# A change to a kernel

A Trainium2 kernel in raw Bass. Each change is traced through the code before it is run; then its result is given, and at the end why.

## The inputs

The reference program's inputs, by name, type and shape:

~~~text
x: float32 [50000, 128]
src: int32 [25000]
dst: int32 [25000]
edge_attr_32: float32 [25000, 32]
node_vec: float32 [50000]
L0_gnn_mW1: float32 [290, 128]
L0_gnn_mb1: float32 [128]
L0_gnn_mW2: float32 [128, 128]
L0_gnn_mb2: float32 [128]
L0_gnn_uW1: float32 [257, 128]
L0_gnn_ub1: float32 [128]
L0_gnn_uW2: float32 [128, 128]
L0_gnn_ub2: float32 [128]
L0_gnn_ln_gamma: float32 [128]
L0_gnn_ln_beta: float32 [128]
~~~

## The kernel

This version passes the check below.

~~~python
from contextlib import ExitStack
import concourse.bass as bass
from concourse import mybir
P = 128
H = 128
EDGE_DIM = 32
NODES = 50000
EDGES = 25000
EPS = 1e-5
E_TILES = 4
E_STEP = E_TILES * P
EDGE_STEPS = -(-EDGES // E_STEP)
EDGES_PAD = EDGE_STEPS * E_STEP
N_TILES = 8
N_STEP = N_TILES * P
NODE_STEPS = -(-NODES // N_STEP)
NODES_PAD = NODE_STEPS * N_STEP
DUMMY = NODES_PAD
TABLE_ROWS = NODES_PAD + P
ROW = 1 + H
FEAT = 1 + EDGE_DIM + 1
SRC_ROW = 1 + EDGE_DIM + ROW
RING = 4
NEAR = 1024
EDGES_AHEAD, X_AHEAD = 3, 4
PIECES = 2
SCATTER_LAG = 5
NODE_LAG = 6
X_ON_VECTOR = 3
X_TILES_AT = (4, 6, 8)[:X_ON_VECTOR]
X_EARLY = 2
N_PARTS = 9 * N_TILES
PART_GROUPS = 1 + -(-NODE_STEPS // N_TILES)
MAGIC = 0x5F3759DF
C_IDENT, C_LOWER, C_DUMMY, C_PLACE = 0, P, 2 * P, 2 * P + 1
EDGE_COLS = EDGES_PAD // P
C_COLS = C_PLACE + EDGE_COLS
WHOLE, EDGES_ONLY, NODES_ONLY = "whole", "edges", "nodes"
def wait(eng, semaphore, count):
    if isinstance(count, int) and count <= 0:
        return
    eng.wait_ge(semaphore, count)
def wait_apart(eng, semaphore, count, passed):
    if isinstance(count, int) and count <= 0:
        return
    eng.wait_ge(semaphore, count)
    eng.sem_inc(passed, 1)
class Step:
    def __init__(self, n, phase, quarter):
        self.n = n
        self.slot = phase % RING
        self.fills4 = quarter + phase // RING
        self.half = phase % 2
        self.fills2 = 2 * quarter + phase // 2
class Iteration:
    def __init__(self, mode, phase, quarter):
        self.mode = mode
        self.phase, self.quarter = phase, quarter
        self.n = RING * quarter + phase
        self.edges, self.nodes = mode != NODES_ONLY, mode != EDGES_ONLY
        self.lag = NODE_LAG if mode == WHOLE else 2
    def _step(self, shift, steps, present):
        n = self.n + shift
        if not present or (isinstance(n, int) and not 0 <= n < steps):
            return None
        return Step(n, self.phase + shift, self.quarter)
    def edge(self, shift):
        return self._step(shift, EDGE_STEPS, self.edges)
    def node(self, shift):
        return self._step(shift - self.lag, NODE_STEPS, self.nodes)
    def clearing(self, shift):
        return self._step(shift, NODE_STEPS, self.edges)
    def edges_upto(self, shift):
        if not self.edges:
            return EDGE_STEPS
        n = self.n + shift + 1
        return min(max(n, 0), EDGE_STEPS) if isinstance(n, int) else n
    def nodes_upto(self, shift):
        if not self.nodes:
            return 0
        n = self.n - self.lag + shift + 1
        return min(max(n, 0), NODE_STEPS) if isinstance(n, int) else n
    def stats_before(self):
        return self.n + (EDGE_STEPS if self.mode == NODES_ONLY else 0)
PIPELINES = {WHOLE: (NODE_LAG + 4, EDGE_STEPS - 2, NODE_STEPS + NODE_LAG + 3),
             EDGES_ONLY: (SCATTER_LAG + 4, EDGE_STEPS - 2, EDGE_STEPS + SCATTER_LAG),
             NODES_ONLY: (8, NODE_STEPS - 1, NODE_STEPS + 5)}
def run_pipeline(eng, mode, body):
    first, last, total = PIPELINES[mode]
    first = -(-first // RING)
    last = last // RING
    for n in range(first * RING):
        body(Iteration(mode, n % RING, n // RING))
    with eng.Fori(first, last) as quarter:
        for phase in range(RING):
            body(Iteration(mode, phase, quarter))
    for n in range(last * RING, total):
        body(Iteration(mode, n % RING, n // RING))
def gnn_layer(nc, rows, ends, dst_place, attr, node_vec, mW1, mb1, mW2, mb2, uW1, ub1, uW2, ub2,
              gamma, beta, consts, out):
    f32, bf16, i32 = mybir.dt.float32, mybir.dt.bfloat16, mybir.dt.int32
    ALU, ACT, AX = mybir.AluOpType, mybir.ActivationFunctionType, mybir.AxisListType
    ends_v = ends.rearrange("(s p t) c -> s p (t c)", p=P, t=E_TILES)
    dst_v = dst_place.rearrange("(s n) -> s n", n=E_STEP)
    attr_v = attr.rearrange("(s p t) f -> s p t f", p=P, t=E_TILES)
    rows_v = rows.rearrange("(s p j) f -> s p j f", p=P, j=N_TILES)
    out_v = out.rearrange("(s p j) f -> s p j f", p=P, j=N_TILES)
    table = nc.dram_tensor("table", (TABLE_ROWS, H), f32, kind="Internal").ap()
    table_v = table[0:NODES_PAD, :].rearrange("(s p j) f -> s p j f", p=P, j=N_TILES)
    ctx = ExitStack()
    with ctx:
        def sb(name, shape, dt=f32):
            return ctx.enter_context(nc.sbuf_tensor(name, shape, dt))
        def pb(name, shape, dt=f32):
            return ctx.enter_context(nc.psum_tensor(name, shape, dt))
        def sem(name):
            return ctx.enter_context(nc.semaphore(name))
        const = sb("const_sb", [P, C_COLS])
        ident, lower = const[:, C_IDENT:C_IDENT + P], const[:, C_LOWER:C_LOWER + P]
        dummy_row, place = const[:, C_DUMMY:C_DUMMY + 1], const[:, C_PLACE:C_PLACE + EDGE_COLS]
        ident_b = sb("ident_b", [P, P], bf16)
        w_src, w_dst, w_feat = sb("w_src", [P, H]), sb("w_dst", [P, H]), sb("w_feat", [FEAT, H])
        w_node, w_agg, w_msg, w_msg_t = sb("w_node", [P, H]), sb("w_agg", [P, H]), sb("w_msg", [P, H]), sb("w_msg_t", [P, H])
        w_fold, w_out = sb("w_fold", [P, H]), sb("w_out", [P, H])
        mb1_col, ub1_col, mb2_col, w_coord_col = (sb(n, [P, 1]) for n in ("mb1_col", "ub1_col", "mb2_col", "w_coord_col"))
        gamma_b, beta_b = sb("gamma_b", [P, 1, H]), sb("beta_b", [P, 1, H])
        bias_rest = sb("bias_rest", [1, 2, 3, H])
        bias_part = sb("bias_part", [1, 2, 3, H], bf16)
        bias_rows = sb("bias_rows", [96, 2, H], bf16)
        ones_rows = sb("ones_rows", [96, P], bf16)
        coord = sb("coord", [P, NODE_STEPS, N_TILES])
        coord_rest = sb("coord_rest", [P, NODE_STEPS, N_TILES])
        coord_part = sb("coord_part", [P, NODE_STEPS, N_TILES, 3, 3], bf16)
        wc_part = sb("wc_part", [P, 3], bf16)
        wc_rest = sb("wc_rest", [P, 3])
        wc_cols = sb("wc_cols", [P, N_TILES, N_TILES, 3, 3], bf16)
        wc_rows = sb("wc_rows", [N_PARTS, N_TILES, H], bf16)
        coord_t = sb("coord_t", [N_PARTS, NODE_STEPS, P], bf16)
        zeros = sb("zeros", [P, N_TILES, H])
        dst_all = sb("dst_all", [P, EDGE_COLS], i32)
        off_place, off_square = sb("off_place", [P, EDGE_COLS]), sb("off_square", [P, EDGE_COLS])
        off_most, off_max, near = sb("off_most", [P, 1]), sb("off_max", [1, 1]), sb("near", [1, 1], i32)
        end_idx = [sb(f"end_idx{b}", [P, E_TILES, 2], i32) for b in range(RING)]
        dst_row = [sb(f"dst_row{b}", [P, E_STEP], i32) for b in range(RING)]
        src_in = [sb(f"src_in{b}", [P, E_TILES, SRC_ROW]) for b in range(RING)]
        dst_in = [sb(f"dst_in{b}", [P, E_TILES, ROW]) for b in range(RING)]
        ends_norm = [sb(f"ends_norm{b}", [P, 2 * E_TILES, H]) for b in range(2)]
        ends_t, feat_t = sb("ends_t", [P, 2 * E_STEP]), sb("feat_t", [FEAT, E_STEP])
        hidden_e, msg, sums = sb("hidden_e", [P, E_STEP]), sb("msg", [P, E_STEP]), [sb(f"sums{b}", [P, E_TILES, H]) for b in range(RING)]
        equal = [sb(f"equal{b}", [P, E_TILES, P]) for b in range(RING)]
        upto, own_off = sb("upto", [P, E_TILES]), sb("own_off", [P, E_TILES])
        row_off = sb("row_off", [P, E_TILES])
        table_row = [sb(f"table_row{b}", [P, E_TILES], i32) for b in range(RING)]
        x_in = [sb(f"x_in{b}", [P, N_TILES, ROW]) for b in range(RING)]
        agg_in = [sb(f"agg_in{b}", [P, N_TILES, H]) for b in range(2)]
        x_norm = [sb(f"x_norm{b}", [P, N_TILES, H]) for b in range(2)]
        x_beta = [sb(f"x_beta{b}", [P, N_TILES, H]) for b in range(2)]
        h_t = [sb(f"h_t{b}", [P, N_STEP]) for b in range(2)]
        hidden_n = sb("hidden_n", [P, N_STEP])
        y_norm = [sb(f"y_norm{b}", [P, N_TILES, H]) for b in range(2)]
        scaled = sb("scaled", [P, N_TILES, H])
        y_out = [sb(f"y_out{b}", [P, N_TILES, H]) for b in range(2)]
        NS = 3 * N_TILES
        stats = sb("stats", [P, NS, 6])
        s_add, s_sub, s_m2, s_m2s, s_sq, var = (
            sb(n, [P, NS]) for n in ("s_add", "s_sub", "s_m2", "s_m2s", "s_sq", "var"))
        guess, halley, root_a, root_b, root_c, root_d, newton_a, newton_b = (
            sb(n, [P, NS]) for n in ("guess", "halley", "root_a", "root_b", "root_c", "root_d", "newton_a", "newton_b"))
        rstd = [sb(f"rstd{b}", [P, NS]) for b in range(RING)]
        minus = [sb(f"minus{b}", [P, NS]) for b in range(RING)]
        ps_t = pb("ps_t", [P, N_STEP])
        ps_hid = pb("ps_hid", [P, N_STEP])
        ps_upd = pb("ps_upd", [P, N_STEP])
        ps_e = pb("ps_e", [P, E_STEP])
        ps_f = pb("ps_f", [P, E_STEP])
        sp_passed, pool_passed = sem("sp_passed"), sem("pool_passed")
        consts_loaded, weights_loaded = sem("consts_loaded"), sem("weights_loaded")
        zeros_made, dummies_cleared = sem("zeros_made"), sem("dummies_cleared")
        cleared = [sem(f"cleared{b}") for b in range(RING)]
        near_known = sem("near_known")
        off_most_ready, off_row_ready = sem("off_most_ready"), sem("off_row_ready")
        weights_multiplied, weights_copied = sem("weights_multiplied"), sem("weights_copied")
        setup_ops, setup_ready, bias_spread = sem("setup_ops"), sem("setup_ready"), sem("bias_spread")
        parts_ready, parts_transposed, parts_copied = sem("parts_ready"), sem("parts_transposed"), sem("parts_copied")
        edge_loaded = [sem(f"edge_loaded{b}") for b in range(RING)]
        gathered = [sem(f"gathered{b}") for b in range(RING)]
        x_loaded = [sem(f"x_loaded{b}") for b in range(RING)]
        agg_loaded = [sem(f"agg_loaded{b}") for b in range(2)]
        stored = [sem(f"stored{b}") for b in range(2)]
        feat_joined, ends_norm_ready = sem("feat_joined"), sem("ends_norm_ready")
        ends_transposed, ends_copied = sem("ends_transposed"), sem("ends_copied")
        hidden_e_summed, hidden_e_ready = sem("hidden_e_summed"), sem("hidden_e_ready")
        msg_summed, msg_ready = sem("msg_summed"), sem("msg_ready")
        equal_ready, rows_ready, row_ops = sem("equal_ready"), sem("rows_ready"), sem("row_ops")
        sums_summed, sums_ready = sem("sums_summed"), sem("sums_ready")
        scattered = sem("scattered")
        x_beta_ready, x_norm_ready, x_norm_rest_ready = sem("x_beta_ready"), sem("x_norm_ready"), sem("x_norm_rest_ready")
        x_transposed, x_copied = sem("x_transposed"), sem("x_copied")
        hidden_n_summed, hidden_n_ready = sem("hidden_n_summed"), sem("hidden_n_ready")
        update_summed, y_norm_ready = sem("update_summed"), sem("y_norm_ready")
        scaled_ready, out_ready = sem("scaled_ready"), sem("out_ready")
        stat_ops, rstd_ready = sem("stat_ops"), sem("rstd_ready")
        block = ctx.enter_context(nc.Block())
        def near_flag(eng):
            eng.wait_ge(near_known, 1)
            return eng.value_load(near[0:1, 0:1], min_val=0, max_val=1)
        N_WEIGHTS = 16
        @block.sync
        def _(sp):
            sp.dma_start(dst_all[:, :], dst_place.rearrange("(p j) -> p j", p=P)).then_inc(consts_loaded, 16)
            sp.dma_start(const[:, :], consts).then_inc(consts_loaded, 16)
            def transfer(dst, source, done):
                each = N_TILES // PIECES
                for piece in range(PIECES):
                    part = slice(piece * each, (piece + 1) * each)
                    sp.dma_start(dst[:, part, :], source[:, part, :]).then_inc(done, 16)
            def load_edges(s):
                b = s.slot
                wait_apart(sp, gathered[b], s.fills4 * 32 * E_TILES, sp_passed)
                wait_apart(sp, rows_ready, s.n - RING + 1, sp_passed)
                wait_apart(sp, ends_transposed, s.n - RING + 1, sp_passed)
                sp.dma_start(end_idx[b][:, :, :].rearrange("p t c -> p (t c)"), ends_v[s.n]).then_inc(edge_loaded[b], 16)
                sp.dma_start(dst_row[b][:, :], dst_v[bass.ds(s.n, 1), :].broadcast_to([P, E_STEP])).then_inc(edge_loaded[b], 16)
                sp.dma_start(src_in[b][:, :, 1:1 + EDGE_DIM], attr_v[s.n]).then_inc(edge_loaded[b], 16)
            def load_nodes(k):
                b = k.slot
                wait_apart(sp, x_norm_ready, k.n - RING + 1, sp_passed)
                wait_apart(sp, x_norm_rest_ready, k.n - RING + 1, sp_passed)
                wait_apart(sp, x_beta_ready, k.n - RING + 1, sp_passed)
                transfer(x_in[b], rows_v[k.n], x_loaded[b])
            def clear(block):
                wait_apart(sp, cleared[block.slot], 16 * PIECES * block.fills4, sp_passed)
                transfer(table_v[block.n], zeros, cleared[block.slot])
            def body(it):
                if it.mode == EDGES_ONLY and isinstance(it.n, int) and it.n == 0:
                    with sp.Fori(0, NODE_STEPS // RING) as quarter:
                        for phase in range(RING):
                            clear(Step(RING * quarter + phase, phase, quarter))
                    for n in range(NODE_STEPS // RING * RING, NODE_STEPS):
                        clear(Step(n, n % RING, n // RING))
                if it.mode == WHOLE and (block := it.clearing(0)):
                    clear(block)
                if k := it.node(0):
                    b = k.half
                    reach = k.n + 2 if it.mode == WHOLE else EDGE_STEPS
                    wait_apart(sp, scattered, 16 * E_TILES * (min(reach, EDGE_STEPS) if isinstance(reach, int) else reach), sp_passed)
                    wait_apart(sp, hidden_n_summed, k.n - 1, sp_passed)
                    transfer(agg_in[b], table_v[k.n], agg_loaded[b])
                if k := it.node(-3):
                    b = k.half
                    wait_apart(sp, out_ready, k.n + 1, sp_passed)
                    transfer(out_v[k.n], y_out[b], stored[b])
                if (k := it.node(3)) and not (isinstance(k.n, int) and k.n < X_AHEAD):
                    load_nodes(k)
                if (s := it.edge(2)) and not (isinstance(s.n, int) and s.n < EDGES_AHEAD):
                    load_edges(s)
            for n in range(EDGES_AHEAD):
                load_edges(Step(n, n, 0))
            sp.wait_ge(zeros_made, 1)
            sp.dma_start(table[DUMMY:TABLE_ROWS, :], zeros[:, 0, :]).then_inc(dummies_cleared, 16)
            for n in range(X_AHEAD):
                load_nodes(Step(n, n, 0))
            flag = near_flag(sp)
            with sp.If(flag > 0):
                run_pipeline(sp, WHOLE, body)
            with sp.Else():
                run_pipeline(sp, EDGES_ONLY, body)
                run_pipeline(sp, NODES_ONLY, body)
            for b in range(2):
                sp.wait_ge(stored[b], 16 * PIECES * ((NODE_STEPS + 1 - b) // 2))
        @block.gpsimd
        def _(pool):
            nc.gpsimd.memset(zeros[:, :, :], 0.0).then_inc(zeros_made, 1)
            def gather(s, t, side, dst):
                nc.gpsimd.indirect_dma_start(
                    out=dst, out_offset=None, in_=rows,
                    in_offset=bass.IndirectOffsetOnAxis(ap=end_idx[s.slot][:, t, side:side + 1], axis=0),
                ).then_inc(gathered[s.slot], 16)
            def body(it):
                new, old = it.edge(0), it.edge(-SCATTER_LAG)
                if new:
                    wait_apart(pool, edge_loaded[new.slot], (new.fills4 + 1) * 48, pool_passed)
                    wait_apart(pool, ends_norm_ready, new.n - RING + 1, pool_passed)
                    wait_apart(pool, ends_transposed, new.n - RING + 1, pool_passed)
                for t in range(E_TILES):
                    if old:
                        if t == 0:
                            wait_apart(pool, sums_ready, old.n + 1, pool_passed)
                            wait_apart(pool, rows_ready, old.n + 1, pool_passed)
                            if isinstance(old.n, int) and old.n == 0:
                                pool.wait_ge(dummies_cleared, 16)
                            if it.mode == WHOLE:
                                if near_clear := it.clearing(1 - SCATTER_LAG):
                                    wait_apart(pool, cleared[near_clear.slot], 16 * PIECES * (near_clear.fills4 + 1), pool_passed)
                                if isinstance(old.n, int) and old.n == 0:
                                    pool.wait_ge(cleared[0], 16 * PIECES)
                            elif isinstance(old.n, int) and old.n == 0:
                                for b in range(RING):
                                    pool.wait_ge(cleared[b], 16 * PIECES * len(range(b, NODE_STEPS, RING)))
                        wait_apart(pool, scattered, 16 * (E_TILES * old.n + t), pool_passed)
                        nc.gpsimd.indirect_dma_start(
                            out=table, out_offset=bass.IndirectOffsetOnAxis(ap=table_row[old.slot][:, t:t + 1], axis=0),
                            in_=sums[old.slot][:, t, :], in_offset=None, compute_op=ALU.add,
                        ).then_inc(scattered, 16)
                    if new:
                        gather(new, t, 0, src_in[new.slot][:, t, 1 + EDGE_DIM:SRC_ROW])
                        gather(new, t, 1, dst_in[new.slot][:, t, :])
            flag = near_flag(pool)
            with pool.If(flag > 0):
                run_pipeline(pool, WHOLE, body)
            with pool.Else():
                run_pipeline(pool, EDGES_ONLY, body)
            pool.wait_ge(scattered, 16 * E_TILES * EDGE_STEPS)
        @block.tensor
        def _(pe):
            def cols(t):
                return slice(t * P, (t + 1) * P)
            pe.wait_ge(consts_loaded, 32)
            pe.wait_ge(off_most_ready, 1)
            nc.tensor.transpose(ps_f[0:1, 0:P], off_most[:, :], ident).then_inc(off_row_ready, 1)
            pe.wait_ge(weights_loaded, 16 * N_WEIGHTS)
            nc.tensor.transpose(ps_e[:, 0:P], w_msg[:, :], ident).then_inc(weights_multiplied, 1)
            pe.wait_ge(weights_copied, 1)
            nc.tensor.matmul(ps_hid[:, 0:P], w_msg_t[:, :], w_agg[:, :], start=True, stop=True)
            nc.tensor.matmul(ps_upd[0:1, 0:P], mb2_col[:, :], w_agg[:, :], start=True, stop=True).then_inc(weights_multiplied, 1)
            pe.wait_ge(parts_ready, 1)
            for g in range(PART_GROUPS):
                if g >= 2:
                    pe.wait_ge(parts_copied, g - 1)
                bank = (ps_t[0:N_PARTS, 0:E_STEP] if g % 2 == 0 else ps_t[0:N_PARTS, E_STEP:N_STEP]).bitcast(bf16)
                for j in range(N_TILES):
                    if g == 0:
                        last = nc.tensor.transpose(bank[:, cols(j)], wc_cols[:, j, :, :, :].rearrange("p j a w -> p (j a w)"), ident_b[:, :])
                    elif (k := (g - 1) * N_TILES + j) < NODE_STEPS:
                        last = nc.tensor.transpose(bank[:, cols(j)], coord_part[:, k, :, :, :].rearrange("p j a w -> p (j a w)"), ident_b[:, :])
                last.then_inc(parts_transposed, 1)
            pe.wait_ge(parts_copied, PART_GROUPS)
            pe.wait_ge(setup_ready, 1)
            pe.wait_ge(bias_spread, 1)
            def body(it):
                nxt, k, own, e, old = it.node(1), it.node(0), it.edge(-1), it.edge(-2), it.edge(-3)
                if k:
                    pe.wait_ge(x_copied, k.n + 1)
                    wait(pe, hidden_n_ready, k.n)
                    pe.wait_ge(agg_loaded[k.half], 16 * PIECES * (k.fills2 + 1))
                    for j in range(N_TILES):
                        if j % E_TILES == 0:
                            bank = slice(j * P, j * P + E_STEP)
                            nc.tensor.matmul(ps_hid[:, bank], w_node[:, :], h_t[k.half][:, bank], start=True, stop=False)
                        nc.tensor.matmul(ps_hid[:, cols(j)], wc_rows[:, j, :], coord_t[:, k.n, :], start=False, stop=False)
                        last = nc.tensor.matmul(ps_hid[:, cols(j)], agg_in[k.half][:, j, :], ident, is_transpose=True,
                                                start=False, stop=j % E_TILES == E_TILES - 1)
                    last.then_inc(hidden_n_summed, 1)
                if old:
                    pe.wait_ge(msg_ready, old.n + 1)
                    pe.wait_ge(equal_ready, old.n + 1)
                    wait(pe, ends_copied, it.edges_upto(-2))
                    for t in range(E_TILES):
                        last = nc.tensor.matmul(ps_f[:, cols(t)], equal[old.slot][:, t, :], msg[:, cols(t)], start=True, stop=True)
                    last.then_inc(sums_summed, 1)
                if e:
                    pe.wait_ge(ends_copied, e.n + 1)
                    wait(pe, msg_ready, e.n)
                    nc.tensor.matmul(ps_e[:, :], w_src[:, :], ends_t[:, 0:E_STEP], start=True, stop=False)
                    nc.tensor.matmul(ps_e[:, :], w_dst[:, :], ends_t[:, E_STEP:], start=False, stop=False)
                    nc.tensor.matmul(ps_e[:, :], w_feat[:, :], feat_t[:, :], start=False, stop=True).then_inc(hidden_e_summed, 1)
                if nxt:
                    pe.wait_ge(x_norm_ready, nxt.n + 1)
                    pe.wait_ge(x_norm_rest_ready, nxt.n + 1)
                    wait(pe, x_copied, nxt.n)
                    wait(pe, ends_copied, it.edges_upto(-2))
                    for j in range(N_TILES):
                        last = nc.tensor.transpose(ps_t[:, cols(j)], x_norm[nxt.half][:, j, :], ident)
                    last.then_inc(x_transposed, 1)
                if k:
                    pe.wait_ge(hidden_n_ready, k.n + 1)
                    for j in range(N_TILES):
                        if j % E_TILES == 0:
                            wait(pe, y_norm_ready, 2 * k.n - 1 + j // E_TILES)
                        nc.tensor.matmul(ps_upd[:, cols(j)], ones_rows[:, :], bias_rows[:, 1, :], start=True, stop=False)
                        nc.tensor.matmul(ps_upd[:, cols(j)], hidden_n[:, cols(j)], w_out[:, :], start=False, stop=False)
                        last = nc.tensor.matmul(ps_upd[:, cols(j)], h_t[k.half][:, cols(j)], ident, is_transpose=True, start=False, stop=True)
                        if j % E_TILES == E_TILES - 1:
                            last.then_inc(update_summed, 1)
                if e:
                    pe.wait_ge(hidden_e_ready, e.n + 1)
                    for t in range(E_TILES):
                        nc.tensor.matmul(ps_e[:, cols(t)], ones_rows[:, :], bias_rows[:, 0, :], start=True, stop=False)
                        last = nc.tensor.matmul(ps_e[:, cols(t)], hidden_e[:, cols(t)], w_fold[:, :], start=False, stop=True)
                    last.then_inc(msg_summed, 1)
                if own:
                    pe.wait_ge(ends_norm_ready, own.n + 1)
                    wait(pe, ends_copied, own.n)
                    wait(pe, x_copied, it.nodes_upto(1))
                    for t in range(2 * E_TILES):
                        nc.tensor.transpose(ps_t[:, cols(t)], ends_norm[own.half][:, t, :], ident)
                    pe.wait_ge(edge_loaded[own.slot], (own.fills4 + 1) * 48)
                    pe.wait_ge(gathered[own.slot], (own.fills4 + 1) * 32 * E_TILES)
                    pe.wait_ge(feat_joined, own.n + 1)
                    wait(pe, sums_ready, it.edges_upto(-3))
                    for t in range(E_TILES):
                        last = nc.tensor.transpose(ps_f[:, cols(t)], src_in[own.slot][:, t, 0:P], ident)
                    last.then_inc(ends_transposed, 1)
            flag = near_flag(pe)
            with pe.If(flag > 0):
                run_pipeline(pe, WHOLE, body)
            with pe.Else():
                run_pipeline(pe, EDGES_ONLY, body)
                run_pipeline(pe, NODES_ONLY, body)
        @block.scalar
        def _(act):
            loads = (
                (w_src[:, :], mW1[0:H, :]), (w_dst[:, :], mW1[H:2 * H, :]),
                (w_feat[0:1, :], mW1[2 * H + EDGE_DIM + 1:2 * H + EDGE_DIM + 2, :]),
                (w_feat[1:1 + EDGE_DIM + 1, :], mW1[2 * H:2 * H + EDGE_DIM + 1, :]),
                (w_node[:, :], uW1[0:H, :]), (w_agg[:, :], uW1[H:2 * H, :]), (w_msg[:, :], mW2),
                (w_out[:, :], uW2), (mb1_col[:, :], mb1.rearrange("(p o) -> p o", o=1)),
                (ub1_col[:, :], ub1.rearrange("(p o) -> p o", o=1)),
                (mb2_col[:, :], mb2.rearrange("(p o) -> p o", o=1)),
                (w_coord_col[:, :], uW1[2 * H:2 * H + 1, :].rearrange("o n -> n o")),
                (bias_rest[0:1, 1, 0, :], ub2.rearrange("(o n) -> o n", o=1)),
                (gamma_b[:, 0, :], gamma.rearrange("(o n) -> o n", o=1).broadcast_to([P, H])),
                (beta_b[:, 0, :], beta.rearrange("(o n) -> o n", o=1).broadcast_to([P, H])),
                (coord[:, :, :], node_vec.rearrange("(s p j) -> p s j", p=P, j=N_TILES)))
            assert len(loads) == N_WEIGHTS
            for dst, source in loads:
                act.dma_start(dst, source).then_inc(weights_loaded, 16)
            act.wait_ge(weights_multiplied, 1)
            nc.scalar.activation(w_msg_t[:, :], ps_e[:, 0:P], ACT.Copy).then_inc(weights_copied, 1)
            act.wait_ge(weights_multiplied, 2)
            nc.scalar.activation(w_fold[:, :], ps_hid[:, 0:P], ACT.Copy)
            nc.scalar.activation(bias_rest[0:1, 0, 0, :], ps_upd[0:1, 0:P], ACT.Copy).then_inc(weights_copied, 1)
            for g in range(PART_GROUPS):
                act.wait_ge(parts_transposed, g + 1)
                bank = (ps_t[0:N_PARTS, 0:E_STEP] if g % 2 == 0 else ps_t[0:N_PARTS, E_STEP:N_STEP]).bitcast(bf16)
                if g == 0:
                    dst, n = wc_rows[:, :, :], N_TILES
                else:
                    n = min(N_TILES, NODE_STEPS - (g - 1) * N_TILES)
                    dst = coord_t[:, (g - 1) * N_TILES:(g - 1) * N_TILES + n, :]
                nc.scalar.activation(dst.rearrange("q j p -> q (j p)"), bank[:, 0:n * P], ACT.Copy).then_inc(parts_copied, 1)
            act.wait_ge(setup_ready, 1)
            for w in range(3):
                last = nc.scalar.activation(bias_rows[32 * w:32 * w + 1, :, :], bias_part[0:1, :, w, :], ACT.Copy)
            last.then_inc(bias_spread, 1)
            def body(it):
                nxt, near_nxt, k, prev = it.node(2), it.node(1), it.node(0), it.node(-1)
                own, e, old = it.edge(-1), it.edge(-2), it.edge(-3)
                now, was = it.phase, (it.phase - 1) % RING
                def norm(dst, source, c, slot):
                    return nc.scalar.activation(dst, source, ACT.Identity, bias=minus[slot][:, c:c + 1], scale=rstd[slot][:, c:c + 1])
                if own:
                    act.wait_ge(rstd_ready, it.stats_before())
                    act.wait_ge(gathered[own.slot], (own.fills4 + 1) * 32 * E_TILES)
                    wait(act, ends_transposed, own.n - 1)
                    for t in range(E_TILES):
                        norm(ends_norm[own.half][:, E_TILES + t, :], dst_in[own.slot][:, t, 1:], E_TILES + t, was)
                if old:
                    act.wait_ge(msg_summed, old.n + 1)
                    wait(act, sums_summed, old.n)
                    nc.scalar.activation(msg[:, :], ps_e[:, :], ACT.Copy).then_inc(msg_ready, 1)
                if e:
                    act.wait_ge(ends_transposed, e.n + 1)
                    wait(act, hidden_e_summed, e.n)
                    nc.scalar.activation(ends_t[:, :], ps_t[:, :], ACT.Relu)
                    nc.scalar.activation(feat_t[:, :], ps_f[0:FEAT, :], ACT.Copy).then_inc(ends_copied, 1)
                if near_nxt:
                    act.wait_ge(rstd_ready, it.stats_before())
                    act.wait_ge(x_loaded[near_nxt.slot], 16 * PIECES * (near_nxt.fills4 + 1))
                    for j in range(X_EARLY, N_TILES - X_ON_VECTOR):
                        last = norm(x_norm[near_nxt.half][:, j, :], x_in[near_nxt.slot][:, j, 1:], 2 * E_TILES + j, was)
                    last.then_inc(x_norm_ready, 1)
                if k:
                    act.wait_ge(hidden_n_summed, k.n + 1)
                    wait(act, update_summed, 2 * k.n)
                    nc.scalar.activation(hidden_n[:, :], ps_hid[:, :], ACT.Silu, bias=ub1_col[:, :]).then_inc(hidden_n_ready, 1)
                if old:
                    act.wait_ge(sums_summed, old.n + 1)
                    wait(act, scattered, 16 * E_TILES * (old.n - RING + 1))
                    nc.scalar.activation(sums[old.slot][:, :, :].rearrange("p t f -> p (t f)"), ps_f[:, :], ACT.Copy).then_inc(sums_ready, 1)
                if prev:
                    act.wait_ge(rstd_ready, it.stats_before() + 1)
                    act.wait_ge(update_summed, 2 * prev.n + 2)
                    wait(act, scaled_ready, prev.n - 1)
                    for j in range(N_TILES):
                        last = norm(y_norm[prev.half][:, j, :], ps_upd[:, j * P:(j + 1) * P], 2 * E_TILES + N_TILES + j, now)
                        if j % E_TILES == E_TILES - 1:
                            last.then_inc(y_norm_ready, 1)
                if near_nxt:
                    act.wait_ge(x_transposed, near_nxt.n + 1)
                    wait(act, update_summed, 2 * near_nxt.n - 2)
                    nc.scalar.activation(h_t[near_nxt.half][:, :], ps_t[:, :], ACT.Relu).then_inc(x_copied, 1)
                if e:
                    act.wait_ge(hidden_e_summed, e.n + 1)
                    wait(act, msg_summed, e.n)
                    nc.scalar.activation(hidden_e[:, :], ps_e[:, :], ACT.Silu, bias=mb1_col[:, :]).then_inc(hidden_e_ready, 1)
                if own:
                    for t in range(E_TILES):
                        last = norm(ends_norm[own.half][:, t, :], src_in[own.slot][:, t, FEAT:], t, was)
                    last.then_inc(ends_norm_ready, 1)
                if nxt:
                    act.wait_ge(rstd_ready, it.stats_before() + 1)
                    act.wait_ge(x_loaded[nxt.slot], 16 * PIECES * (nxt.fills4 + 1))
                    wait(act, x_transposed, nxt.n - 1)
                    for j in range(X_EARLY):
                        norm(x_norm[nxt.half][:, j, :], x_in[nxt.slot][:, j, 1:], 2 * E_TILES + j, now)
            flag = near_flag(act)
            with act.If(flag > 0):
                run_pipeline(act, WHOLE, body)
            with act.Else():
                run_pipeline(act, EDGES_ONLY, body)
                run_pipeline(act, NODES_ONLY, body)
        STAT_OPS = 13
        @block.vector
        def _(dve):
            V = nc.vector
            dve.wait_ge(consts_loaded, 32)
            V.tensor_tensor(off_place[:, :], dst_all[:, :], place, ALU.subtract).then_inc(setup_ops, 1)
            dve.wait_ge(setup_ops, 1)
            V.tensor_tensor(off_square[:, :], off_place[:, :], off_place[:, :], ALU.mult).then_inc(setup_ops, 1)
            dve.wait_ge(setup_ops, 2)
            V.tensor_reduce(off_most[:, :], off_square[:, :], AX.X, ALU.max).then_inc(off_most_ready, 1)
            V.tensor_copy(ident_b[:, :], ident)
            V.memset(bias_rows[:, :, :], 0.0)
            V.memset(ones_rows[:, :], 1.0)
            V.memset(wc_cols[:, :, :, :, :], 0.0).then_inc(setup_ops, 1)
            dve.wait_ge(off_row_ready, 1)
            V.tensor_reduce(off_max[:, :], ps_f[0:1, 0:P], AX.X, ALU.max).then_inc(setup_ops, 1)
            dve.wait_ge(setup_ops, 4)
            V.tensor_scalar(near[:, :], off_max[:, :], float(NEAR) ** 2, None, ALU.is_le).then_inc(near_known, 1)
            dve.wait_ge(weights_loaded, 16 * N_WEIGHTS)
            done = 4
            for part in range(3):
                c_from, w_from = (coord, w_coord_col[:, :]) if part == 0 else (coord_rest, wc_rest[:, part - 1:part])
                V.tensor_copy(wc_part[:, part:part + 1], w_from)
                V.tensor_copy(coord_part[:, :, :, part, :],
                              c_from[:, :, :].rearrange("p s (j o) -> p (s j) o", o=1).broadcast_to([P, NODE_STEPS * N_TILES, 3])
                              .rearrange("p (s j) w -> p s j w", j=N_TILES)).then_inc(setup_ops, 1)
                done += 1
                dve.wait_ge(setup_ops, done)
                if part < 2:
                    V.tensor_tensor(wc_rest[:, part:part + 1], w_from, wc_part[:, part:part + 1], ALU.subtract)
                    V.tensor_tensor(coord_rest[:, :, :], c_from[:, :, :], coord_part[:, :, :, part, 0], ALU.subtract).then_inc(setup_ops, 1)
                    done += 1
                    dve.wait_ge(setup_ops, done)
            for j in range(N_TILES):
                last = V.tensor_copy(wc_cols[:, j, j, :, :], wc_part[:, :].rearrange("p (o w) -> p o w", o=1).broadcast_to([P, 3, 3]))
            last.then_inc(parts_ready, 1)
            dve.wait_ge(weights_copied, 2)
            for part in range(3):
                V.tensor_copy(bias_part[:, :, part, :], bias_rest[:, :, part, :]).then_inc(setup_ops if part < 2 else setup_ready, 1)
                if part < 2:
                    done += 1
                    dve.wait_ge(setup_ops, done)
                    V.tensor_tensor(bias_rest[:, :, part + 1, :], bias_rest[:, :, part, :], bias_part[:, :, part, :],
                                    ALU.subtract).then_inc(setup_ops, 1)
                    done += 1
                    dve.wait_ge(setup_ops, done)
            def body(it):
                new, nxt, prev = it.edge(0), it.node(2), it.node(-1)
                own, near_nxt, done = it.edge(-1), it.node(1), it.node(-2)
                b, was = it.phase, (it.phase - 1) % RING
                HALF = N_TILES // 2
                def beside(n):
                    if own and n < E_TILES:
                        if n == 0:
                            dve.wait_ge(edge_loaded[own.slot], (own.fills4 + 1) * 48)
                            wait(dve, sums_summed, own.n - RING + 1)
                        last = V.scalar_tensor_tensor(
                            equal[own.slot][:, n, :], dst_row[own.slot][:, :].rearrange("p (j t) -> p t j", t=E_TILES)[:, n, :],
                            end_idx[own.slot][:, n, 1:2], lower, ALU.is_equal, ALU.mult, accum_out=upto[:, n:n + 1])
                        if n == E_TILES - 1:
                            last.then_inc(equal_ready, 1)
                            V.tensor_scalar(own_off[:, :], end_idx[own.slot][:, :, 1], dummy_row, None, ALU.subtract).then_inc(row_ops, 1)
                    if own and n == E_TILES + 1:
                        dve.wait_ge(row_ops, 2 * own.n + 1)
                        V.scalar_tensor_tensor(row_off[:, :], upto[:, :], 1.5, own_off[:, :], ALU.is_lt, ALU.mult).then_inc(row_ops, 1)
                    if own and n == E_TILES + 5:
                        dve.wait_ge(row_ops, 2 * own.n + 2)
                        wait(dve, scattered, 16 * E_TILES * (own.n - RING + 1))
                        V.tensor_scalar(table_row[own.slot][:, :], row_off[:, :], dummy_row, None, ALU.add).then_inc(rows_ready, 1)
                    if done and n in (12, 13):
                        part = slice(0, HALF) if n == 12 else slice(HALF, N_TILES)
                        dve.wait_ge(y_norm_ready, 2 * done.n + 2)
                        last = V.tensor_tensor(scaled[:, part, :], y_norm[done.half][:, part, :],
                                               gamma_b[:, :, :].broadcast_to([P, HALF, H]), ALU.mult)
                        if n == 13:
                            last.then_inc(scaled_ready, 1)
                    if done and n in (14, 15):
                        part = slice(0, HALF) if n == 14 else slice(HALF, N_TILES)
                        dve.wait_ge(scaled_ready, done.n + 1)
                        dve.wait_ge(x_beta_ready, done.n + 1)
                        wait(dve, stored[done.half], 16 * PIECES * done.fills2)
                        last = V.tensor_tensor(y_out[done.half][:, part, :], scaled[:, part, :], x_beta[done.half][:, part, :], ALU.add)
                        if n == 15:
                            last.then_inc(out_ready, 1)
                    if near_nxt and n in X_TILES_AT:
                        j = N_TILES - X_ON_VECTOR + X_TILES_AT.index(n)
                        c = 2 * E_TILES + j
                        if n == X_TILES_AT[0]:
                            dve.wait_ge(rstd_ready, it.stats_before())
                            wait(dve, x_transposed, near_nxt.n - 1)
                        last = V.tensor_scalar(x_norm[near_nxt.half][:, j, :], x_in[near_nxt.slot][:, j, 1:],
                                               rstd[was][:, c:c + 1], minus[was][:, c:c + 1], ALU.mult, ALU.add)
                        if n == X_TILES_AT[-1]:
                            last.then_inc(x_norm_rest_ready, 1)
                    if prev and n in (16, 17):
                        part = slice(0, HALF) if n == 16 else slice(HALF, N_TILES)
                        wait(dve, out_ready, prev.n - 1)
                        last = V.tensor_tensor(x_beta[prev.half][:, part, :], x_in[prev.slot][:, part, 1:],
                                               beta_b[:, :, :].broadcast_to([P, HALF, H]), ALU.add)
                        if n == 17:
                            last.then_inc(x_beta_ready, 1)
                if not (new or nxt or prev):
                    for n in (16, 17, 12, 13, 14, 15, *range(12)):
                        beside(n)
                    return
                base = it.stats_before() * STAT_OPS
                lo = 0 if new else 2 * E_TILES if nxt else 2 * E_TILES + N_TILES
                hi = 2 * E_TILES + 2 * N_TILES if prev else 2 * E_TILES + N_TILES if nxt else 2 * E_TILES
                at = slice(lo, hi)
                for n in (16, 17):
                    beside(n)
                if nxt:
                    dve.wait_ge(x_loaded[nxt.slot], 16 * PIECES * (nxt.fills4 + 1))
                    for j in range(N_TILES):
                        last = V.bn_stats(stats[:, 2 * E_TILES + j, :], x_in[nxt.slot][:, j, 1:])
                if new:
                    dve.wait_ge(gathered[new.slot], (new.fills4 + 1) * 32 * E_TILES)
                    V.tensor_copy(src_in[new.slot][:, :, 0:1], dst_in[new.slot][:, :, 0:1]).then_inc(feat_joined, 1)
                    for t in range(E_TILES):
                        V.bn_stats(stats[:, t, :], src_in[new.slot][:, t, FEAT:])
                        last = V.bn_stats(stats[:, E_TILES + t, :], dst_in[new.slot][:, t, 1:])
                for n in (12, 13, 14, 15):
                    beside(n)
                if prev:
                    for j in range(N_TILES):
                        if j % E_TILES == 0:
                            dve.wait_ge(update_summed, 2 * prev.n + 1 + j // E_TILES)
                        last = V.bn_stats(stats[:, 2 * E_TILES + N_TILES + j, :], ps_upd[:, j * P:(j + 1) * P])
                last.then_inc(stat_ops, 1)
                beside(0)
                dve.wait_ge(stat_ops, base + 1)
                V.tensor_tensor(s_sub[:, at], stats[:, at, 1], stats[:, at, 4], ALU.subtract)
                V.tensor_tensor(s_m2[:, at], stats[:, at, 2], stats[:, at, 5], ALU.add)
                V.tensor_tensor(s_add[:, at], stats[:, at, 1], stats[:, at, 4], ALU.add).then_inc(stat_ops, 1)
                beside(1)
                dve.wait_ge(stat_ops, base + 2)
                V.scalar_tensor_tensor(s_sq[:, at], s_sub[:, at], 0.25, s_sub[:, at], ALU.mult, ALU.mult)
                V.tensor_scalar(s_m2s[:, at], s_m2[:, at], 1.0 / H, EPS, ALU.mult, ALU.add).then_inc(stat_ops, 1)
                beside(2)
                dve.wait_ge(stat_ops, base + 3)
                V.tensor_tensor(var[:, at], s_m2s[:, at], s_sq[:, at], ALU.add).then_inc(stat_ops, 1)
                beside(3)
                dve.wait_ge(stat_ops, base + 4)
                V.tensor_scalar(guess[:, at].bitcast(i32), var[:, at].bitcast(i32), -0.5, MAGIC, ALU.mult, ALU.add).then_inc(stat_ops, 1)
                beside(4)
                dve.wait_ge(stat_ops, base + 5)
                V.tensor_tensor(root_a[:, at], guess[:, at], guess[:, at], ALU.mult).then_inc(stat_ops, 1)
                beside(5)
                dve.wait_ge(stat_ops, base + 6)
                V.tensor_tensor(root_b[:, at], root_a[:, at], var[:, at], ALU.mult).then_inc(stat_ops, 1)
                beside(6)
                dve.wait_ge(stat_ops, base + 7)
                V.tensor_scalar(root_c[:, at], root_b[:, at], 0.375, -1.25, ALU.mult, ALU.add).then_inc(stat_ops, 1)
                beside(7)
                dve.wait_ge(stat_ops, base + 8)
                V.tensor_tensor(root_d[:, at], root_c[:, at], root_b[:, at], ALU.mult).then_inc(stat_ops, 1)
                beside(8)
                dve.wait_ge(stat_ops, base + 9)
                V.scalar_tensor_tensor(halley[:, at], root_d[:, at], 1.875, guess[:, at], ALU.add, ALU.mult).then_inc(stat_ops, 1)
                beside(9)
                dve.wait_ge(stat_ops, base + 10)
                V.tensor_tensor(newton_a[:, at], halley[:, at], halley[:, at], ALU.mult).then_inc(stat_ops, 1)
                beside(10)
                dve.wait_ge(stat_ops, base + 11)
                V.scalar_tensor_tensor(newton_b[:, at], newton_a[:, at], -0.5, var[:, at], ALU.mult, ALU.mult).then_inc(stat_ops, 1)
                beside(11)
                dve.wait_ge(stat_ops, base + 12)
                wait(dve, ends_norm_ready, it.edges_upto(-RING))
                wait(dve, x_norm_ready, it.nodes_upto(-2))
                V.scalar_tensor_tensor(rstd[b][:, at], newton_b[:, at], 1.5, halley[:, at], ALU.add, ALU.mult).then_inc(stat_ops, 1)
                dve.wait_ge(stat_ops, base + STAT_OPS)
                V.scalar_tensor_tensor(minus[b][:, at], s_add[:, at], -0.5, rstd[b][:, at], ALU.mult, ALU.mult).then_inc(rstd_ready, 1)
            flag = near_flag(dve)
            with dve.If(flag > 0):
                run_pipeline(dve, WHOLE, body)
            with dve.Else():
                run_pipeline(dve, EDGES_ONLY, body)
                run_pipeline(dve, NODES_ONLY, body)
def kernel(x, src, dst, edge_attr_32, node_vec, L0_gnn_mW1, L0_gnn_mb1, L0_gnn_mW2, L0_gnn_mb2, L0_gnn_uW1,
           L0_gnn_ub1, L0_gnn_uW2, L0_gnn_ub2, L0_gnn_ln_gamma, L0_gnn_ln_beta):
    import numpy as np
    import concourse.bacc as bacc
    from concourse.bass_utils import run_bass_kernel_spmd
    x, node_vec, src, dst, attr = (np.asarray(a) for a in (x, node_vec, src, dst, edge_attr_32))
    vec = np.zeros(NODES_PAD, node_vec.dtype)
    vec[:NODES] = node_vec
    rows = np.zeros((NODES_PAD, ROW), x.dtype)
    rows[:NODES, 1:] = x
    rows[:NODES, 0] = node_vec
    ends = np.full((EDGES_PAD, 2), NODES, src.dtype)
    ends[:EDGES, 0] = src
    ends[:EDGES, 1] = dst
    dst_place = np.full(EDGES_PAD, NODES, dst.dtype)
    dst_place[:EDGES] = dst
    attr_pad = np.zeros((EDGES_PAD, EDGE_DIM), attr.dtype)
    attr_pad[:EDGES] = attr
    consts = np.zeros((P, C_COLS), np.float32)
    consts[:, C_IDENT:C_IDENT + P] = np.eye(P)
    consts[:, C_LOWER:C_LOWER + P] = np.tri(P)
    consts[:, C_DUMMY] = DUMMY + np.arange(P)
    consts[:, C_PLACE:] = (np.arange(EDGES_PAD) * (NODES // EDGES)).reshape(P, EDGE_COLS)
    arrays = {"rows": rows, "ends": ends, "dst": dst_place, "attr": attr_pad, "node_vec": vec,
              "mW1": L0_gnn_mW1, "mb1": L0_gnn_mb1, "mW2": L0_gnn_mW2, "mb2": L0_gnn_mb2,
              "uW1": L0_gnn_uW1, "ub1": L0_gnn_ub1, "uW2": L0_gnn_uW2, "ub2": L0_gnn_ub2,
              "gamma": L0_gnn_ln_gamma, "beta": L0_gnn_ln_beta, "consts": consts}
    nc = bacc.Bacc("TRN2", target_bir_lowering=False, num_devices=1)
    arrays = {f"in_{n}": np.ascontiguousarray(a) for n, a in arrays.items()}
    args = [nc.dram_tensor(n, a.shape, mybir.dt.from_np(a.dtype), kind="ExternalInput").ap() for n, a in arrays.items()]
    out = nc.dram_tensor("out", (NODES_PAD, H), mybir.dt.float32, kind="ExternalOutput").ap()
    gnn_layer(nc, *args, out)
    result = run_bass_kernel_spmd(nc, [arrays], core_ids=[0])
    return result.results[0]["out"][:NODES]
~~~

## The check

Each version is built for the chip and then run in the instruction-level simulator with its race detector on. The run must end, and the outputs must be finite and agree with the reference within bounds. A version can fail by a data race, a semaphore race, a deadlock, NaN or inf, wrong values, a read of memory that it has not written, or a refusal by the build. The simulator fills memory that was never written with NaN and refuses most reads of bytes that still belong to an earlier tile. The race detector takes semaphore waits and drains, with what follows from them, as order. Queue order serves between TensorE's matmuls and transposes, except in the row-tile case below; on another engine it does not order a compute instruction's write after an earlier compute instruction's read, whatever the distance. It also counts as data races, when nothing orders them, two engines on one PSUM bank and 32-partition quadrant, reads included; two matmuls from different row tiles of one tiling mode into one bank and quadrant; and two Pool instructions in which different Q7 cores both read or both write the same 16 partitions, the cores being counted from each operand's start partition. A wait on an engine's compute instruction covers its earlier compute instructions. Most reads of SBUF or PSUM bytes last written under another tensor's name are refused, padding included.

## Change 1, to the kernel above

~~~diff
--- before.py
+++ after.py
@@ -22,7 +22,7 @@
 SRC_ROW = 1 + EDGE_DIM + ROW
 RING = 4
 NEAR = 1024
-EDGES_AHEAD, X_AHEAD = 3, 4
+EDGES_AHEAD, X_AHEAD = 2, 3
 PIECES = 2
 SCATTER_LAG = 5
 NODE_LAG = 6
@@ -174,7 +174,8 @@
         ps_e = pb("ps_e", [P, E_STEP])
         ps_f = pb("ps_f", [P, E_STEP])
         sp_passed, pool_passed = sem("sp_passed"), sem("pool_passed")
-        consts_loaded, weights_loaded = sem("consts_loaded"), sem("weights_loaded")
+        consts_loaded, fold_loaded = sem("consts_loaded"), sem("fold_loaded")
+        weights_loaded, late_loaded = sem("weights_loaded"), sem("late_loaded")
         zeros_made, dummies_cleared = sem("zeros_made"), sem("dummies_cleared")
         cleared = [sem(f"cleared{b}") for b in range(RING)]
         near_known = sem("near_known")
@@ -204,7 +205,7 @@
         def near_flag(eng):
             eng.wait_ge(near_known, 1)
             return eng.value_load(near[0:1, 0:1], min_val=0, max_val=1)
-        N_WEIGHTS = 16
+        N_FOLD, N_WEIGHTS, N_LATE = 4, 8, 4
         @block.sync
         def _(sp):
             sp.dma_start(dst_all[:, :], dst_place.rearrange("(p j) -> p j", p=P)).then_inc(consts_loaded, 16)
@@ -271,6 +272,12 @@
         @block.gpsimd
         def _(pool):
             nc.gpsimd.memset(zeros[:, :, :], 0.0).then_inc(zeros_made, 1)
+            for dst, source in (
+                    (coord[:, :, :], node_vec.rearrange("(s p j) -> p s j", p=P, j=N_TILES)),
+                    (w_coord_col[:, :], uW1[2 * H:2 * H + 1, :].rearrange("o n -> n o")),
+                    (gamma_b[:, 0, :], gamma.rearrange("(o n) -> o n", o=1).broadcast_to([P, H])),
+                    (beta_b[:, 0, :], beta.rearrange("(o n) -> o n", o=1).broadcast_to([P, H]))):
+                pool.dma_start(dst, source).then_inc(late_loaded, 16)
             def gather(s, t, side, dst):
                 nc.gpsimd.indirect_dma_start(
                     out=dst, out_offset=None, in_=rows,
@@ -318,7 +325,7 @@
             pe.wait_ge(consts_loaded, 32)
             pe.wait_ge(off_most_ready, 1)
             nc.tensor.transpose(ps_f[0:1, 0:P], off_most[:, :], ident).then_inc(off_row_ready, 1)
-            pe.wait_ge(weights_loaded, 16 * N_WEIGHTS)
+            pe.wait_ge(fold_loaded, 16 * N_FOLD)
             nc.tensor.transpose(ps_e[:, 0:P], w_msg[:, :], ident).then_inc(weights_multiplied, 1)
             pe.wait_ge(weights_copied, 1)
             nc.tensor.matmul(ps_hid[:, 0:P], w_msg_t[:, :], w_agg[:, :], start=True, stop=True)
@@ -327,7 +334,7 @@
             for g in range(PART_GROUPS):
                 if g >= 2:
                     pe.wait_ge(parts_copied, g - 1)
-                bank = (ps_t[0:N_PARTS, 0:E_STEP] if g % 2 == 0 else ps_t[0:N_PARTS, E_STEP:N_STEP]).bitcast(bf16)
+                bank = (ps_hid[0:N_PARTS, 0:E_STEP] if g % 2 == 0 else ps_hid[0:N_PARTS, E_STEP:N_STEP]).bitcast(bf16)
                 for j in range(N_TILES):
                     if g == 0:
                         last = nc.tensor.transpose(bank[:, cols(j)], wc_cols[:, j, :, :, :].rearrange("p j a w -> p (j a w)"), ident_b[:, :])
@@ -335,6 +342,7 @@
                         last = nc.tensor.transpose(bank[:, cols(j)], coord_part[:, k, :, :, :].rearrange("p j a w -> p (j a w)"), ident_b[:, :])
                 last.then_inc(parts_transposed, 1)
             pe.wait_ge(parts_copied, PART_GROUPS)
+            pe.wait_ge(weights_loaded, 16 * N_WEIGHTS)
             pe.wait_ge(setup_ready, 1)
             pe.wait_ge(bias_spread, 1)
             def body(it):
@@ -409,21 +417,18 @@
                 run_pipeline(pe, NODES_ONLY, body)
         @block.scalar
         def _(act):
-            loads = (
-                (w_src[:, :], mW1[0:H, :]), (w_dst[:, :], mW1[H:2 * H, :]),
-                (w_feat[0:1, :], mW1[2 * H + EDGE_DIM + 1:2 * H + EDGE_DIM + 2, :]),
-                (w_feat[1:1 + EDGE_DIM + 1, :], mW1[2 * H:2 * H + EDGE_DIM + 1, :]),
-                (w_node[:, :], uW1[0:H, :]), (w_agg[:, :], uW1[H:2 * H, :]), (w_msg[:, :], mW2),
-                (w_out[:, :], uW2), (mb1_col[:, :], mb1.rearrange("(p o) -> p o", o=1)),
-                (ub1_col[:, :], ub1.rearrange("(p o) -> p o", o=1)),
-                (mb2_col[:, :], mb2.rearrange("(p o) -> p o", o=1)),
-                (w_coord_col[:, :], uW1[2 * H:2 * H + 1, :].rearrange("o n -> n o")),
-                (bias_rest[0:1, 1, 0, :], ub2.rearrange("(o n) -> o n", o=1)),
-                (gamma_b[:, 0, :], gamma.rearrange("(o n) -> o n", o=1).broadcast_to([P, H])),
-                (beta_b[:, 0, :], beta.rearrange("(o n) -> o n", o=1).broadcast_to([P, H])),
-                (coord[:, :, :], node_vec.rearrange("(s p j) -> p s j", p=P, j=N_TILES)))
-            assert len(loads) == N_WEIGHTS
-            for dst, source in loads:
+            for dst, source in (
+                    (w_msg[:, :], mW2), (w_agg[:, :], uW1[H:2 * H, :]),
+                    (mb2_col[:, :], mb2.rearrange("(p o) -> p o", o=1)),
+                    (bias_rest[0:1, 1, 0, :], ub2.rearrange("(o n) -> o n", o=1))):
+                act.dma_start(dst, source).then_inc(fold_loaded, 16)
+            for dst, source in (
+                    (w_src[:, :], mW1[0:H, :]), (w_dst[:, :], mW1[H:2 * H, :]),
+                    (w_feat[0:1, :], mW1[2 * H + EDGE_DIM + 1:2 * H + EDGE_DIM + 2, :]),
+                    (w_feat[1:1 + EDGE_DIM + 1, :], mW1[2 * H:2 * H + EDGE_DIM + 1, :]),
+                    (mb1_col[:, :], mb1.rearrange("(p o) -> p o", o=1)),
+                    (w_node[:, :], uW1[0:H, :]), (w_out[:, :], uW2),
+                    (ub1_col[:, :], ub1.rearrange("(p o) -> p o", o=1))):
                 act.dma_start(dst, source).then_inc(weights_loaded, 16)
             act.wait_ge(weights_multiplied, 1)
             nc.scalar.activation(w_msg_t[:, :], ps_e[:, 0:P], ACT.Copy).then_inc(weights_copied, 1)
@@ -432,7 +437,7 @@
             nc.scalar.activation(bias_rest[0:1, 0, 0, :], ps_upd[0:1, 0:P], ACT.Copy).then_inc(weights_copied, 1)
             for g in range(PART_GROUPS):
                 act.wait_ge(parts_transposed, g + 1)
-                bank = (ps_t[0:N_PARTS, 0:E_STEP] if g % 2 == 0 else ps_t[0:N_PARTS, E_STEP:N_STEP]).bitcast(bf16)
+                bank = (ps_hid[0:N_PARTS, 0:E_STEP] if g % 2 == 0 else ps_hid[0:N_PARTS, E_STEP:N_STEP]).bitcast(bf16)
                 if g == 0:
                     dst, n = wc_rows[:, :, :], N_TILES
                 else:
@@ -528,7 +533,7 @@
             V.tensor_reduce(off_max[:, :], ps_f[0:1, 0:P], AX.X, ALU.max).then_inc(setup_ops, 1)
             dve.wait_ge(setup_ops, 4)
             V.tensor_scalar(near[:, :], off_max[:, :], float(NEAR) ** 2, None, ALU.is_le).then_inc(near_known, 1)
-            dve.wait_ge(weights_loaded, 16 * N_WEIGHTS)
+            dve.wait_ge(late_loaded, 16 * N_LATE)
             done = 4
             for part in range(3):
                 c_from, w_from = (coord, w_coord_col[:, :]) if part == 0 else (coord_rest, wc_rest[:, part - 1:part])
~~~

### Trace

1. The hunks in order.
- `EDGES_AHEAD, X_AHEAD` go from 3, 4 to 2, 3: the sync prologue, and the skip tests before `load_edges` and `load_nodes`.
- New semaphores `fold_loaded` and `late_loaded` appear beside `weights_loaded`.
- `N_WEIGHTS = 16` becomes `N_FOLD, N_WEIGHTS, N_LATE = 4, 8, 4`.
- Pool gains four DMAs after its memset (`coord`, `w_coord_col`, `gamma_b`, `beta_b`), each +16 on `late_loaded`.
- PE waits on `fold_loaded` before the `w_msg` transpose.
- PE's part transposes go to `ps_hid` instead of `ps_t`.
- PE waits on `weights_loaded` after the part loop.
- ACT issues four fold loads and eight others.
- ACT's part copies read `ps_hid` instead of `ps_t`.
- DVE waits on `late_loaded` in place of `weights_loaded`.

2. Does the smaller prologue skip or repeat a load? The prologue now loads edges 0 and 1. At n = 0, `it.edge(2)` gives s.n = 2, which is not below `EDGES_AHEAD` = 2, so edge step 2 is loaded there into slot 2 with fills4 = 0; its waits have counts 0, -1 and -1 and are left out. n = 1 loads 3. For nodes in WHOLE mode, `node(3)` is n - 3: n = 6 gives k.n = 3, phase 2 - 3 = -1, slot 3, fills4 = 1 + (-1) = 0. In NODES_ONLY (lag 2), k.n = n + 1, so n = 2 loads 3. Each step is loaded once, and these trips lie in the unrolled head (12 trips for WHOLE and EDGES_ONLY, 8 for NODES_ONLY), where n is an int.

3. Could the later loads close a cycle? At WHOLE n = 6, sync first waits `scattered` for `reach` = 2, that is 128. That needs Pool's scatter of edge step 1 at Pool trip 6, which needs `sums_ready` 2 from ACT trip 4 and the loads of edge step 6, issued by sync at trip 4. Node step 3 is first wanted by DVE at trip 7 (`node(2)` = n - 4). Nothing at Pool trip 6 needs DVE trip 7. In EDGES_ONLY, edge 2 follows the 49 clears, which wait only on `cleared`. No cycle is found.

4. Do the counts add up? Fold: `w_msg`, `w_agg`, `mb2_col`, `bias_rest` row 1, four, and the wait is 64. Weights: `w_src`, `w_dst`, two pieces of `w_feat`, `mb1_col`, `w_node`, `w_out`, `ub1_col`, eight, and the wait is 128. Late: four, wait 64. Together these are the sixteen former loads.

5. Is each loaded buffer covered at its reader?
- PE reads `w_msg`, `w_agg` and `mb2_col` after `pe.wait_ge(fold_loaded, 16 * N_FOLD)`.
- DVE reads `bias_rest` row 1 after `dve.wait_ge(weights_copied, 2)`. That increment follows ACT's `weights_multiplied` 2, which follows PE's fold wait, so the DMA is covered through the chain.
- `coord`, `w_coord_col`, `gamma_b` and `beta_b` are read only by DVE, after `late_loaded`.
- `mb1_col` and `ub1_col` are ACT biases, used after `hidden_e_summed` or `hidden_n_summed`. PE raises those only in its body, after the `weights_loaded` wait.

6. Are the Pool DMAs legal? They are plain f32 copies into SBUF, with no transpose. `coord` has runs of 8 elements: 128 x 49 = 6272 runs. The Trainium skill's DMA page gives the software ring an SBUF carveout of 16 partitions per ring; at 16 KiB per partition and 16 bytes per descriptor that holds 16384, and 6272, spread evenly by the 128 partitions over the 16 engines (392 each), fits. The memset before them touches only `zeros`.

7. Now `ps_hid`. It is [128, 1024] f32, 4 KiB per partition, two banks. The earlier setup use is `nc.tensor.matmul(ps_hid[:, 0:P], w_msg_t[:, :], w_agg[:, :], ...)`, in the first bank. ACT reads it with `nc.scalar.activation(w_fold[:, :], ps_hid[:, 0:P], ACT.Copy)`, and its completion is covered by the next activation's `weights_copied` increment, to 2. The new g = 0 target is `ps_hid[0:N_PARTS, 0:E_STEP]` as bf16, with N_PARTS = 72: the same bank, partitions 0 to 71. Column blocks j = 0 and 1 occupy bytes 0 to 511, exactly those of f32 columns 0 to 127.

8. What makes PE's g = 0 transpose follow ACT's read? PE's list after the two matmuls is `pe.wait_ge(parts_ready, 1)`, then the loop, where `if g >= 2:` guards the only `parts_copied` wait. PE's own `weights_copied` wait is for 1, the copy of `w_msg_t`, which precedes the read in question. So only `parts_ready` could carry the order.

9. What stands before `parts_ready` on DVE? The waits are `consts_loaded`, `setup_ops` (DVE's own), `off_row_ready` (from PE's first transpose), `late_loaded` (from Pool's DMAs) and `setup_ops` again. `dve.wait_ge(weights_copied, 2)` comes after `last.then_inc(parts_ready, 1)`. Nothing in the chain comes from ACT at all, so `parts_ready` says nothing of the `w_fold` copy.

10. Could another edge help? ACT's read itself waits `weights_multiplied` 2, which orders it after PE's matmuls but not before PE's later transposes. ACT's wait `parts_transposed` g + 1 stands after the read in ACT's own queue and gives PE nothing. In the version before, g = 0 went to `ps_t`, which no setup copy reads, so the missing edge had no effect. Here PE's write and ACT's read of the same bytes are unordered. The Trainium skill's PSUM page also names this pairing, a TensorE write with a ScalarE read on one bank and quadrant, as a collision to be guarded by a semaphore.

11. Is the long `coord` load a shield? It probably delays the transposes past the copy in time, but the check counts semaphore order, not elapsed time. The g = 1 transposes go to the second bank and meet no setup read. From g = 2 on, `parts_copied` 1 follows ACT's earlier copies, so the later groups are ordered.

12. Remaining places: the body's first `ps_hid` matmul comes after `pe.wait_ge(parts_copied, PART_GROUPS)` with 8 groups, so it follows the last part copy. The `ps_upd` row read by ACT meets no PE write until the body, which waits on `setup_ready`, itself after `weights_copied` 2. Both close.

13. Weighing: the loads, counts and prologue hold. The one fault is the g = 0 transpose into the first bank of `ps_hid`, with no wait on `weights_copied` 2 between it and ACT's `w_fold` read. It lies in setup, before either pipeline branch. The forecast is a data race, reported between PE's transpose and ACT's activation on `ps_hid`.

Verdict before the run: it fails with a data race (chance of passing: 5 in 100).

### Result

The version failed with a data race.

~~~text
PsumBankConflict: PSUM bank conflict (core 0): PE WRITE(ps_hid) and the earlier Activation READ(ps_hid) both use PSUM bank 2, partitions 0-31, and nothing orders them: the earlier instruction is Activation instruction #14 and engine PE is only synchronized with Activation instructions through #13.
Prior Instruction I-7964 : ACT Activation wait:S[weights_multiplied]>=2 out=[dt.float32@w_fold_set:[[128, 128], [1, 128]]] in=[dt.float32@ps_hid_set:[[1024, 128], [1, 128]], 0, 1, 0] func=ActivationFunctionType.Copy 
Current Instruction I-3996 :  PE Matmult wait:S[parts_ready]>=1 out=[dt.bfloat16@ps_hid_set:[[2048, 72], [1, 128]]] in=[dt.bfloat16@ident_b_set:[[128, 128], [1, 128]], dt.bfloat16@wc_cols_set:[[576, 128], [1, 72]]] start_tensor_calc=True stop_tensor_calc=True is_transpose=True tile_size=(128, 128) tile_position=(0, 0) 
~~~

## Trying a fix

Steps 7 to 10 found this fault. Activation #14 is the `w_fold` copy; #13 fits the `w_msg_t` copy behind `weights_copied` 1, after twelve ACT loads. PE's Matmult waiting `parts_ready` is the g = 0 transpose into bank 2. PE needs `weights_copied` 2 first.

~~~diff
--- before.py
+++ after.py
@@ -331,4 +331,5 @@
             nc.tensor.matmul(ps_hid[:, 0:P], w_msg_t[:, :], w_agg[:, :], start=True, stop=True)
             nc.tensor.matmul(ps_upd[0:1, 0:P], mb2_col[:, :], w_agg[:, :], start=True, stop=True).then_inc(weights_multiplied, 1)
+            pe.wait_ge(weights_copied, 2)
             pe.wait_ge(parts_ready, 1)
             for g in range(PART_GROUPS):
~~~

The second `weights_copied` increment comes after ACT's `w_fold` copy, so the g = 0 transposes follow that read. It depends only on `weights_multiplied` 2, which PE raises before the new wait, so no cycle arises, and 2 is the final count. Group 1 uses the other bank; later groups wait for `parts_copied`. The remaining risk is a later fault, in the shortened prologue or the Pool loads, that this early stop hid; the recount finds none. Chance of passing: 90 in 100.

The patched version passed the check.

The run confirms that ordering `weights_copied` 2 before the g = 0 transposes cures the race and that nothing else fails the check; the patched version was not run on a chip. The move to `ps_hid` and the other parts of the change stay. Given up is any overlap of the first two transpose groups with the `w_fold` copy, and with the `bias_rest` copy that carries the increment.

## Why change 1 failed

The deciding rule, in the check and on the Trainium skill's PSUM page, is that the accesses of two engines to one bank and quadrant must be ordered, as by a semaphore wait or what follows from one. Before the change, g = 0 wrote `ps_t`, which nothing had touched; that separate buffer protected the lines, not a wait.

A chip has no guard either: an overlap raises `PSUM_COLLISION` and can corrupt the read, and an earlier write would put transposed parts into `w_fold`. How often the timing allows it was not run.

The trace in hindsight. The forecast before the first run was right. Steps 8 and 9 decided it: PE's `weights_copied` wait stops at 1, and `parts_ready` carries nothing from ACT.

Step 10 is false in "`ps_t`, which no setup copy reads": ACT's eight part copies (PART_GROUPS = 1 + 7) read it, each after `parts_transposed` g + 1. What holds is that no copy before g = 0 reads it.

Step 11's "It probably delays the transposes past the copy in time" is a guess, not run; the verdict did not rest on it. The trace named no second fault. The patched version keeps the new loads, counts and prologue, so the doubts of steps 2 to 6 are settled for the check.

To carry over. When a PSUM scratch use moves to another buffer, list the reads and writes that other engines make of the new banks in the same 32-partition quadrants, before and after the moved use. For each, find what orders the two accesses, also on the first trips, where a loop guard such as `if g >= 2:` skips the wait.
